# A change to a kernel

A Trainium2 kernel in raw Bass. Each change is traced through the code before it is run; then its result is given, and at the end why.

## The inputs

From the reference program:

~~~python
kernel_name = 'mk_perceiver_d1_seqx_r4_7192e1'
~~~

The reference program's inputs, by name, type and shape:

~~~text
x: float32 [8, 64, 256]
ctx_1024: float32 [8, 1601, 256]
L0_xattn_Wq: float32 [256, 256]
L0_xattn_bq: float32 [256]
L0_xattn_Wk: float32 [256, 256]
L0_xattn_bk: float32 [256]
L0_xattn_Wv: float32 [256, 256]
L0_xattn_bv: float32 [256]
L0_xattn_Wo: float32 [256, 256]
L0_xattn_bo: float32 [256]
L0_attn_Wq: float32 [256, 256]
L0_attn_bq: float32 [256]
L0_attn_Wk: float32 [256, 256]
L0_attn_bk: float32 [256]
L0_attn_Wv: float32 [256, 256]
L0_attn_bv: float32 [256]
L0_ffn_centroids: float32 [8, 256]
L0_ffn_routing_bias: float32 [8]
L0_ffn_Wfc_r: float32 [8, 1024, 256]
L0_ffn_Wproj_r: float32 [8, 256, 1024]
L0_ffn_Wfc_sh: float32 [2, 1024, 256]
L0_ffn_Wproj_sh: float32 [2, 256, 1024]
~~~

## The kernel

This version passes the check below. Parts that the changes do not touch are left out, as marked.

~~~python
from contextlib import ExitStack
import concourse.bass as bass
from concourse import mybir
ALU = mybir.AluOpType
ACT = mybir.ActivationFunctionType
AX_X = mybir.AxisListType.X
F32 = mybir.dt.float32
F32R = mybir.dt.float32r
U32 = mybir.dt.uint32
P = 128
D = 256
C = D // P
B, SQ, KV = 8, 64, 1601
T = B // 2
N = B * SQ
F = 1024
J = F // P
SHARED, ROUTED, TOP = 2, 8, 2
KT = -(-KV // P)
KREM = KV - (KT - 1) * P
BANK = 512
SCH = -(-KV // BANK)
TG = -(-KT // 4)
STEP_W = C * P + D
EPS = 1e-5
SCALE = 1.0 / 16.0
MASKED = -3.0e38
OVER = (TOP * N - ROUTED) // P
SLOTS = ROUTED + OVER
RING = 4
LEAD = 3
HALF = N // 2
UNITS = 2 * SHARED * J
XWQT, XWKT, XWVT, XWO, AWQ, AWK, AWVT = range(7)
XBQ, XBK, XBV, ABQ, ABK, CENT = range(6)
NCOLS = CENT + ROUTED
EARLY_W = (5, 0, 0)
def scols(ch):
    return slice(ch * BANK, min(KV, (ch + 1) * BANK))
def plan():
    order = []
    for t in range(T - 1):
        c = t - 1
        chain = (lambda *names: [(name, c) for name in names]) if c >= 0 else (lambda *names: [])
        early = EARLY_W[t]
        order += [("T", t, 0), ("T", t, 1), *([("xn3T", c - 1)] if c >= 1 else []), ("T", t, 2), *chain("mixT"),
                  ("T", t, 3), *chain("proj", "norm2"), *([("x_bias", )] if t == 0 else []),
                  *([("W", t, 0, early)] if early else []),
                  ("S", t + 1, 0), *chain("xn2T"), ("S", t + 1, 1), *chain("tq"), ("S", t + 1, 2),
                  *chain("sc", "exp2"), ("S", t + 1, 3), *chain("v"), ("exp", t + 1, 0), ("exp", t + 1, 1),
                  ("W", t, early, early + 2), *chain("probT"), ("exp", t + 1, 2), ("exp", t + 1, 3),
                  ("W", t, early + 2, early + 4), *chain("z", "norm3"), ("W", t, early + 4, KT)]
    t, c = T - 1, T - 2
    order += [("T", t, 0), ("T", t, 1), ("xn3T", c - 1), ("T", t, 2), ("mixT", c), ("T", t, 3), ("proj", c),
              ("norm2", c), ("split", 0), ("W", t, 0, 3), ("split", 1), ("W", t, 3, 5), ("split", 2), ("xn2T", c),
              ("W", t, 5, 7), ("split", 3), ("tq", c), ("W", t, 7, 9), ("sc", c), ("exp2", c), ("split", 4),
              ("W", t, 9, 10), ("v", c), ("lead", 0), ("split", 5), ("W", t, 10, 11), ("lead", 1),
              ("W", t, 11, KT), ("split", 6), ("probT", c), ("lead", 2), ("split", 7), ("unit", 0),
              ("mixT", t), ("z", c), ("unit", 1),
              ("proj", t), ("norm3", c),
              ("unit", 2), ("norm2", t), ("split", 8), ("unit", 3), ("xn3T", c), ("xn2T", t),
              ("split", 9), ("unit", 4), ("tq", t), ("split", 10), ("unit", 5), ("sc", t), ("split", 11), ("unit", 6),
              ("exp2", t), ("v", t), ("unit", 7), ("split", 12), ("split", 13), ("probT", t), ("route", 0),
              ("unit", 8), ("split", 14), ("z", t), ("route", 1), ("unit", 9), ("norm3", t), ("split", 15),
              ("route", 2), ("unit", 10), ("xn3T", t), ("unit", 11), ("route", 3), ("sigmoid", ),
              ("top2", ), ("indices", ),
              ("unit", 12), ("hot", ), ("choices", ), ("unit", 13), ("unit", 14), ("unit", 15), ("rank", ),
              ("place", ), ("place_experts", ), ("unit", 16), ("place_rows", ), ("place_tokens", ),
              ("unit", 17), ("tables", ), ("unit", 18), ("gap", ), ("unit", 19), ("gates", ), ("unit", 20),
              ("unit", 21), ("unit", 22), ("unit", 23), ("shared_out", 0)]
    order += [("unit", 24), ("slot_down", 0), ("unit", 25), ("unit", 26), ("slot_down", 1), ("unit", 27),
              ("unit", 28), ("slot_rows", ), ("unit", 29), ("unit", 30), ("unit", 31), ("shared_out", 1)]
    return order
def build(nc, x_d, ctx_d, ctxT_d, squares_d, cols_d, rows_d, experts_d, out_d, slot_x_d, notes_d, results_d):
    with ExitStack() as whole:
        def sb(name, shape, dt=F32, stack=whole):
            return stack.enter_context(nc.sbuf_tensor(name, shape, dt))
        def sem(name):
            return whole.enter_context(nc.semaphore(name))
# ... lines 80 to 89 left out
        rows = sb("rows", [P, 2 * D + ROUTED])
        vecs = sb("vecs", [P, 2 * C])
        xs = sb("xs", [P, T, D])
# ... lines 93 to 118 left out
        before = sb("before", [P, T, ROUTED])
# ... lines 120 to 124 left out
        after = sb("after", [P, OVER, ROUTED])
# ... lines 126 to 147 left out
            squares = sb("squares", [P, 7, C, D + 1], F32, phase1)
            aq = sb("aq", [P, C, D], F32, phase1)
            wvo = sb("wvo", [P, C, D], F32, phase1)
            a2 = sb("a2", [P, C, D], F32, phase1)
            bcast = sb("bcast", [P, 3, C, P], F32, phase1)
            wrow = sb("wrow", [P, 2, D + 1], F32, phase1)
            product = sb("product", [P, D], F32, phase1)
            qT = sb("qT", [P, C, N], F32, phase1)
            prob = sb("prob", [P, KV], F32, phase1)
            probT = sb("probT", [P, KT, P], F32, phase1)
            mix = sb("mix", [P, D], F32, phase1)
            mixT = sb("mixT", [P, C, P], F32, phase1)
            xn2T = sb("xn2T", [P, C, P], F32, phase1)
            tq = sb("tq", [P, C, P], F32, phase1)
# ... lines 162 to 164 left out
            sm = sb("sm", [P, P], F32, phase1)
# ... lines 166 to 190 left out
        psum = whole.enter_context(nc.psum_tensor("psum", [P, 8 * BANK], F32))
        def bank(b, lo=0, n=BANK):
            return psum[:, b * BANK + lo:b * BANK + lo + n]
        PT = 4
        PO = 6
        CHAIN = 7
        def chain_bank(t):
            return CHAIN if t < T - 1 else PT + 1
        x_in, query_squares_in, squares_in, cols_in, rows_in = (
            sem("x_in"), sem("query_squares_in"), sem("squares_in"), sem("cols_in"), sem("rows_in"))
        ctx_in = [sem("ctx0_in"), sem("ctx1_in")]
        ctxT_in = [[sem("ctxT0_start_in"), sem("ctxT0_rest_in")], [sem("ctxT1_start_in"), sem("ctxT1_rest_in")]]
        raw_in = [sem("raw0_in"), sem("raw1_in")]
        ring_in = [sem(f"ring{b}_in") for b in range(RING)]
        xrow_in, notes_in = [sem(f"xrow{b}_in") for b in range(RING)], sem("notes_in")
        consts = sem("consts")
        pool_own, dve_own = sem("pool_own"), sem("dve_own")
        bcast_ready = sem("bcast_ready")
        fold_ps, fold_act, fold_dve = sem("fold_ps"), sem("fold_act"), sem("fold_dve")
        var_ready, rstd_ready = sem("var_ready"), sem("rstd_ready")
        xn1_ready, xT_ps, xT_sb, q_ps, q_sb = (
            sem("xn1_ready"), sem("xT_ps"), sem("xT_sb"), sem("q_ps"), sem("q_sb"))
        scores_ps, nb_ready, exp_done = sem("scores_ps"), sem("nb_ready"), sem("exp_done")
        probT_ps, probT_act, probT_dve = sem("probT_ps"), sem("probT_act"), sem("probT_dve")
        pv_ps, mix_ready, mixT_ps, mixT_sb = sem("pv_ps"), sem("mix_ready"), sem("mixT_ps"), sem("mixT_sb")
# ... lines 216 to 242 left out
        H_BANKS = (0, 1, 4)
        SHARED_BANK = 2
        SLOT_OUT_BANKS, SLOT_X_BANK = (4, 6), 5
        ROUTE_BANK, RANK_BANK = 6, 7
        ORDER = plan()
        NORMS = {item: 2 + n for n, item in enumerate(item for item in ORDER if item[0] in ("proj", "z"))}
        def unit_at(n):
            return (n // J) % SHARED, n % J, n // (SHARED * J)
        block = whole.enter_context(nc.Block())
        @block.sync
        def _(sp):
            sp.dma_start(squares[:, 0:2], squares_d[:, 0:2]).then_inc(query_squares_in, 16)
            sp.dma_start(xs[:, :, :], x_d.rearrange("(t p) d -> p t d", p=P)).then_inc(x_in, 16)
            sp.dma_start(cols[:, :, :], cols_d.rearrange("(c p) n -> p c n", p=P)).then_inc(cols_in, 16)
            def load_ctxT(t):
                if t >= 2:
                    sp.wait_ge(scores_ps, SCH * (t - 1))
                for half, s in enumerate((slice(0, 2 * BANK), slice(2 * BANK, KV))):
                    sp.dma_start(ctxT[t % 2][:, :, :, s],
                                 ctxT_d[2 * t:2 * t + 2, :, s].rearrange("b (c p) k -> p b c k", p=P)
                                 ).then_inc(ctxT_in[t % 2][half], 16)
            def load_ctx(t):
                if t >= 2:
                    sp.wait_ge(pv_ps, t - 1)
                for b in range(2):
                    sp.dma_start(ctx[t % 2][:, b, 0:KT - 1, :],
                                 ctx_d[2 * t + b, 0:(KT - 1) * P].rearrange("(k p) d -> p k d", p=P)
                                 ).then_inc(ctx_in[t % 2], 16)
                    sp.dma_start(ctx[t % 2][0:KREM, b, KT - 1, :],
                                 ctx_d[2 * t + b, (KT - 1) * P:KV]).then_inc(ctx_in[t % 2], 16)
            load_ctxT(0)
            sp.dma_start(squares[:, 2:7], squares_d[:, 2:7]).then_inc(squares_in, 16)
            sp.dma_start(rows[:, :], rows_d.partition_broadcast(P)).then_inc(rows_in, 16)
            load_ctx(0)
            load_ctxT(1)
            for t in range(1, T - 1):
                load_ctxT(t + 1)
                load_ctx(t)
            load_ctx(T - 1)
            sp.dma_start(raw[0][:, :, :], experts_d[0]).then_inc(raw_in[0], 16)
            sp.wait_ge(pv_ps, T - 1)
            sp.wait_ge(scores_ps, SCH * (T - 1))
            sp.dma_start(raw[1][:, :, :], experts_d[1]).then_inc(raw_in[1], 16)
            sp.wait_ge(consts, 7)
# ... lines 287 to 289 left out
            def load(b, expert):
                sp.dma_start(ring[b][:, :, :], experts_d[bass.ds(expert + SHARED, 1)].rearrange("e p j w -> p (e j) w")
                             ).then_inc(ring_in[b], 16)
# ... lines 293 to 300 left out
            def load_rows(b, slot):
                sp.dma_start(xrow[:, b, :], slots_x[:, bass.ds(slot, 1), :].rearrange("p s d -> p (s d)")
                             ).then_inc(xrow_in[b], 16)
# ... lines 304 to 310 left out
            def feed(b, slot):
                expert = sp.value_load(expert_of[0:1, bass.ds(slot, 1)], min_val=0, max_val=ROUTED - 1)
                sp.wait_ge(xrowT_ps, slot - RING + 1)
                load_rows(b, slot)
                sp.wait_ge(slot_hidden_ps, 2 * (slot - RING) + 2)
                sp.wait_ge(dlo_ready, 2 * (slot - RING) + 2)
                load(b, expert)
# ... lines 318 to 331 left out
        def _(pool):
            own = [0]
            def link(ins):
                own[0] += 1
                ins.then_inc(pool_own, 1)
                pool.wait_ge(pool_own, own[0])
# ... lines 338 to 394 left out
            for slot in range(SLOTS):
                pool.wait_ge(y_rows_ready, slot + 3)
                pool.indirect_dma_start(out=results_d,
                                        out_offset=bass.IndirectOffsetOnAxis(ap=result_row[:, slot:slot + 1], axis=0),
                                        in_=y_rows[:, slot, :], in_offset=None).then_inc(y_rows_out, 16)
        @block.tensor
        def _(pe):
            def mm(out, lhsT, rhs, first, last):
                return pe.matmul(out, lhsT, rhs, start=first, stop=last)
            def fold(b, left, right):
                for m in range(C):
                    for k in range(C):
                        ins = mm(bank(b, m * D, D), squares[:, left, k, m * P:(m + 1) * P],
                                 squares[:, right, k, 0:D], k == 0, k == C - 1)
                ins.then_inc(fold_ps, 1)
            def fold_vec(b, at, left, col):
                for m in range(C):
                    for k in range(C):
                        ins = mm(bank(b, at + m, 1), squares[:, left, k, m * P:(m + 1) * P],
                                 cols[:, k, col:col + 1], k == 0, k == C - 1)
                return ins
            def fold_row(b, spread, right):
                for k in range(C):
                    ins = mm(bank(b, 0, D + 1), bcast[:, spread, k, :], squares[:, right, k, :], k == 0, k == C - 1)
                return ins
            pe.wait_ge(query_squares_in, 16)
            fold(0, XWQT, XWKT)
            pe.wait_ge(cols_in, 16)
            fold_vec(1, D + 1, XWKT, XBQ)
            pe.wait_ge(bcast_ready, 1)
            fold_row(1, 0, XWQT).then_inc(fold_ps, 1)
            pe.wait_ge(consts, 7)
            pe.wait_ge(xn1_ready, T)
            for t in range(T):
# ... lines 429 to 431 left out
                if t % 2 == 1:
                    ins.then_inc(xT_ps, 1)
            pe.wait_ge(fold_act, 1)
            for t in range(T):
                pe.wait_ge(xT_sb, t // 2 + 1)
# ... lines 437 to 441 left out
                if t % 2 == 1:
                    ins.then_inc(q_ps, 1)
            def scores(t, ch):
                if t % 2 == 0 and ch == 0:
                    pe.wait_ge(q_sb, t // 2 + 1)
                if t == 0 and ch == 0:
                    pe.wait_ge(fold_act, 1)
                    pe.wait_ge(fold_dve, 1)
                if ch % 2 == 0:
                    pe.wait_ge(ctxT_in[t % 2][ch // 2], 16 * (t // 2 + 1))
                if t >= 1:
                    pe.wait_ge(exp_done, SCH * (t - 1) + ch + 1)
                s = scols(ch)
                for c in range(C):
                    for b in range(2):
                        ins = mm(psum[b * SQ:(b + 1) * SQ, s], qT[:, c, t * P + b * SQ:t * P + (b + 1) * SQ],
                                 ctxT[t % 2][:, b, c, s], c == 0, c == C - 1)
                ins.then_inc(scores_ps, 1)
            def transpose_probs(t, g):
                if g == 0:
                    pe.wait_ge(exp_done, SCH * (t + 1))
                if g == 0 and t >= 1:
                    pe.wait_ge(probT_act, 3 * t - 1)
                elif g == 1 and t >= 1:
                    pe.wait_ge(probT_act, 3 * t)
                elif g == 2:
                    pe.wait_ge(probT_act, 3 * t + 1)
                elif g == 3:
                    pe.wait_ge(probT_dve, t + 1)
                for k in range(4 * g, min(4 * g + 4, KT)):
                    r = P if k < KT - 1 else KREM
                    ins = pe.transpose(bank(PT + g % 2, (k % 4) * P, P)[0:r, :],
                                       prob[:, k * P:k * P + r], ident[:, :])
                ins.then_inc(probT_ps, 1)
            def weigh(t, k0, k1):
                if k0 == 0:
                    pe.wait_ge(ctx_in[t % 2], 64 * (t // 2 + 1))
                    if t == 0:
                        pe.wait_ge(fold_dve, 4)
                    pe.wait_ge(probT_act, 3 * (t + 1))
                    pe.wait_ge(probT_dve, t + 1)
                    if t >= 1:
                        pe.wait_ge(mix_ready, t)
                for k in range(k0, k1):
                    r = P if k < KT - 1 else KREM
                    for b in range(2):
                        ins = mm(bank(PO, 0, D)[b * SQ:(b + 1) * SQ, :], probT[0:r, k, b * SQ:(b + 1) * SQ],
                                 ctx[t % 2][0:r, b, k, :], k == 0, k == KT - 1)
                if k1 == KT:
                    ins.then_inc(pv_ps, 1)
            def chain_mixT(t):
                pe.wait_ge(mix_ready, t + 1)
                if 1 <= t < T - 1:
                    pe.wait_ge(xn3T_sb, t)
                for c in range(C):
                    ins = pe.transpose(bank(chain_bank(t), c * P, P), mix[:, c * P:(c + 1) * P], ident[:, :])
                ins.then_inc(mixT_ps, 1)
            def chain_proj(t):
                pe.wait_ge(mixT_sb, t + 1)
                if t == 0:
                    pe.wait_ge(fold_act, 2)
                for c in range(C):
                    ins = mm(bank(chain_bank(t), 0, D), mixT[:, c, :], wvo[:, c, :], c == 0, c == C - 1)
                ins.then_inc(proj_ps, 1)
            def chain_xn2T(t):
                pe.wait_ge(xn2_ready, t + 1)
                for c in range(C):
                    ins = pe.transpose(bank(chain_bank(t), c * P, P), xn[:, t, c * P:(c + 1) * P], ident[:, :])
                ins.then_inc(xn2T_ps, 1)
            def chain_tq(t):
                pe.wait_ge(xn2T_sb, t + 1)
                if t == 0:
                    pe.wait_ge(fold_act, 3)
                for m in range(C):
                    for k in range(C):
# ... lines 517 to 519 left out
            def chain_scores(t):
                pe.wait_ge(tq_sb, C * (t + 1))
                for c in range(C):
                    ins = mm(bank(chain_bank(t), 0, P), tq[:, c, :], xn2T[:, c, :], c == 0, c == C - 1)
                ins.then_inc(sc2_ps, 1)
            def chain_v(t):
                pe.wait_ge(sm_ready, t + 1)
                for c in range(C):
                    ins = mm(bank(chain_bank(t), 0, D), xn2T[:, c, :], squares[:, AWVT, c, 0:D], c == 0, c == C - 1)
                ins.then_inc(v_ps, 1)
            def chain_prob2T(t):
                pe.wait_ge(prob2_ready, t + 1)
                pe.wait_ge(v_sb, t + 1)
                pe.transpose(bank(chain_bank(t), 0, P), prob2[:, :], ident[:, :]).then_inc(prob2T_ps, 1)
            def chain_z(t):
                pe.wait_ge(prob2T_sb, t + 1)
                mm(bank(chain_bank(t), 0, D), prob2T[:, :], v2[:, :], True, True).then_inc(z_ps, 1)
            def chain_xn3T(t):
                pe.wait_ge(xn3_ready, t + 1)
                for c in range(C):
                    ins = pe.transpose(bank(chain_bank(t), c * P, P), xn[:, t, c * P:(c + 1) * P], ident[:, :])
                ins.then_inc(xn3T_ps, 1)
            for ch in range(SCH):
                scores(0, ch)
            pe.wait_ge(squares_in, 16)
            for m in range(C):
                for k in range(C):
                    ins = mm(bank(PT, m * D, D), squares[:, XWVT, k, m * P:(m + 1) * P],
                             squares[:, XWO, k, 0:D], k == 0, k == C - 1)
            ins.then_inc(fold_ps, 1)
            for m in range(C):
                for k in range(C):
                    ins = mm(bank(PT + 1, m * D, D), squares[:, AWQ, k, m * P:(m + 1) * P],
                             squares[:, AWK, k, 0:D], k == 0, k == C - 1)
            ins.then_inc(fold_ps, 1)
            pe.wait_ge(q_sb, 2)
            for k in range(C):
                mm(bank(PO, 0, D), bcast[:, 1, k, :], squares[:, XWO, k, 0:D], k == 0, k == C - 1)
            fold_vec(PO, D, AWK, ABQ)
            pe.wait_ge(bcast_ready, 3)
            fold_row(CHAIN, 2, AWQ).then_inc(fold_ps, 1)
            pe.wait_ge(fold_act, 3)
            def route(t):
                pe.wait_ge(xn3T_sb, t + 1)
                for c in range(C):
                    ins = mm(bank(ROUTE_BANK, t * ROUTED, ROUTED), xT[:, c, t * P:(t + 1) * P],
                             cols[:, c, CENT:CENT + ROUTED], c == 0, c == C - 1)
                ins.then_inc(route_ps, 1)
            def ranks():
                pe.wait_ge(chosen_ready, 1)
                mm(bank(RANK_BANK, 0, T * ROUTED), tri[:, :], chosen[:, :, :].rearrange("p t e -> p (t e)"),
                   True, False)
                mm(bank(RANK_BANK, 0, T * ROUTED), ones[:, :], before[:, :, :].rearrange("p t e -> p (t e)"),
                   False, True)
                mm(bank(RANK_BANK, T * ROUTED, ROUTED), ones[:, :], total[:, :], True, True).then_inc(rank_ps, 1)
            def hidden(n, tok):
                w, j, _ = unit_at(n)
# ... lines 577 to 597 left out
            def unit_hidden(n):
                if n >= LEAD:
                    pe.wait_ge(gelu_done, n - LEAD + 1)
                e, j, half = unit_at(n)
                pe.wait_ge(xl_ready, 2 * (half + 1))
                pe.wait_ge(wlo_ready, J * e + j + 1)
                hidden(n, slice(half * HALF, (half + 1) * HALF))
            def unit(n):
                unit_down(n)
                if n + LEAD < UNITS:
                    unit_hidden(n + LEAD)
            def slot_rows(b, n):
                pe.wait_ge(xrow_in[b], 16 * n)
                for c in range(C):
                    ins = pe.transpose(bank(SLOT_X_BANK, c * P, P), xrow[:, b, c * P:(c + 1) * P], ident[:, :])
                ins.then_inc(xrowT_ps, 1)
            mine = {"T": transpose_probs, "S": scores, "W": weigh, "mixT": chain_mixT, "proj": chain_proj,
                    "xn2T": chain_xn2T, "tq": chain_tq, "sc": chain_scores, "v": chain_v,
                    "probT": chain_prob2T, "z": chain_z, "xn3T": chain_xn3T, "lead": unit_hidden,
                    "unit": unit, "route": route, "rank": ranks, "slot_rows": lambda: slot_rows(0, 1)}
            for what, *args in ORDER:
                if what in mine:
                    mine[what](*args)
            def slot_hidden(b, half):
                for j in range(4 * half, 4 * half + 4):
                    for c in range(C):
                        ins = mm(bank(H_BANKS[half], (j % 4) * P, P), ring[b][:, j, c * P:(c + 1) * P],
                                 xrowT[:, c, :], c == 0, c == C - 1)
                ins.then_inc(slot_hidden_ps, 1)
            def slot_start(slot, b, n):
                pe.wait_ge(ring_in[b], 16 * n)
                pe.wait_ge(xrowT_sb, slot + 1)
                slot_hidden(b, 0)
# ... lines 631 to 660 left out
        def _(act):
# ... lines 662 to 677 left out
            def exps(t, ch):
                act.wait_ge(nb_ready, t + 1)
                s = scols(ch)
                act.activation(prob[:, s], psum[:, s], ACT.Exp, bias=nb[:, :], accum_out=lsum[:, t % 2, ch:ch + 1]
                               ).then_inc(exp_done, 1)
            def probT_copy(t, g):
                if g == 1:
                    return
                act.wait_ge(probT_ps, TG * t + g + 1)
                if g == TG - 1:
                    ins = act.activation(probT[0:KREM, KT - 1, :], bank(PT + g % 2, 0, P)[0:KREM, :], ACT.Copy)
                else:
                    ins = act.activation(probT[:, 4 * g:4 * g + 4, :].rearrange("p k n -> p (k n)"),
                                         bank(PT + g % 2), ACT.Copy)
                ins.then_inc(probT_act, 1)
            def xn2T_copy(t):
                act.wait_ge(xn2T_ps, t + 1)
                act.activation(xn2T[:, :, :].rearrange("p c n -> p (c n)"), bank(chain_bank(t), 0, D), ACT.Copy
                               ).then_inc(xn2T_sb, 1)
            def tq_copy(t):
                act.wait_ge(tq_ps, t + 1)
                for c in range(C):
                    act.activation(tq[:, c, :], bank(chain_bank(t), c * P, P), ACT.Identity,
                                   bias=vecs[:, C + c:C + c + 1]).then_inc(tq_sb, 1)
            def exp2(t):
                act.wait_ge(nb2_ready, t + 1)
                act.activation(prob2[:, :], sm[:, :], ACT.Exp, bias=nb2[:, :], accum_out=lsum2[:, :]
                               ).then_inc(prob2_ready, 1)
            def prob2T_copy(t):
                act.wait_ge(prob2T_ps, t + 1)
                act.activation(prob2T[:, :], bank(chain_bank(t), 0, P), ACT.Copy).then_inc(prob2T_sb, 1)
            def xn3T_copy(t):
                tok = slice(t * P, (t + 1) * P)
                act.wait_ge(xn3T_ps, t + 1)
                act.activation(xT[:, :, tok], bank(chain_bank(t), 0, D).rearrange("p (c n) -> p c n", c=C), ACT.Copy
                               ).then_inc(xn3T_sb, 1)
                act.wait_ge(xn3T_sb, t + 1)
                act.activation(xh[:, :, tok], xT[:, :, tok], ACT.Copy).then_inc(xh_ready, 1)
            def split_high(j, w):
                act.activation(whi[w][:, j, :], raw[w][:, j, :], ACT.Copy).then_inc(whi_ready, 1)
# ... lines 718 to 726 left out
            def stage(n):
# ... lines 728 to 732 left out
                if n >= LEAD:
                    act.wait_ge(down_ps, n - LEAD + 1)
                act.activation(hhi[:, n % LEAD, :], hraw[:, n % LEAD, :], ACT.Copy).then_inc(hhi_ready, 1)
            def unit(n):
                if n + LEAD < UNITS:
                    stage(n + LEAD)
            def route():
                act.wait_ge(rz_ready, 2)
                act.activation(sg[:, :, :, :].rearrange("p a t e -> p (a t e)"),
                               rz[:, :, :, :].rearrange("p a t e -> p (a t e)"), ACT.Exp, scale=-1.0
                               ).then_inc(sig_ready, 1)
            def gates():
                act.wait_ge(gap_ready, 1)
                act.activation(gap[:, :], gap[:, :], ACT.Tanh, scale=0.5).then_inc(tanh_done, 1)
            def split_down(b, half):
                steps = slice(4 * half, 4 * half + 4)
                act.activation(dhi[b % 2][:, steps, :], ring[b][:, steps, C * P:STEP_W], ACT.Copy
                               ).then_inc(dhi_ready, 1)
            def first_split_down(half):
                act.wait_ge(ring_in[0], 16)
                split_down(0, half)
            for ch in range(SCH):
                exps(0, ch)
            act.wait_ge(fold_ps, 3)
            act.activation(wvo[:, :, :].rearrange("p c d -> p (c d)"), bank(PT), ACT.Copy).then_inc(fold_act, 1)
            act.wait_ge(fold_ps, 4)
            act.activation(a2[:, :, :].rearrange("p c d -> p (c d)"), bank(PT + 1), ACT.Copy, scale=SCALE
                           ).then_inc(fold_act, 1)
            mine = {"T": probT_copy, "exp": exps, "xn2T": xn2T_copy, "tq": tq_copy, "exp2": exp2,
                    "probT": prob2T_copy, "xn3T": xn3T_copy, "split": split, "unit": unit,
                    "lead": stage, "sigmoid": route, "gates": gates,
                    "slot_down": first_split_down}
            for what, *args in ORDER:
                if what in mine:
                    mine[what](*args)
            def slot_features(slot, half):
                act.wait_ge(slot_hidden_ps, 2 * slot + half + 1)
                act.activation(slot_h[:, half, :], bank(H_BANKS[half]), ACT.Gelu).then_inc(slot_gelu, 1)
                act.wait_ge(slot_gelu, 2 * slot + half + 1)
                act.activation(slot_hhi[:, half, :], slot_h[:, half, :], ACT.Copy).then_inc(slot_hhi_ready, 1)
            def slot_step(slot, b, n, last=False):
                slot_features(slot, 1)
# ... lines 775 to 788 left out
        def _(dve):
            own = [0]
            def link(ins):
                own[0] += 1
                ins.then_inc(dve_own, 1)
                dve.wait_ge(dve_own, own[0])
            def stats_of(t):
                link(dve.bn_stats(stats[:, t, :], xs[:, t, :]))
                link(dve.bn_aggr(mv[:, t, :], stats[:, t, :]))
                dve.tensor_scalar(veps[:, t:t + 1], mv[:, t, 1:2], EPS, None, ALU.add).then_inc(var_ready, 1)
            def norm(t, ready):
                dve.wait_ge(rstd_ready, ready)
                return dve.tensor_scalar(xn[:, t, :], xs[:, t, :], mv[:, t, 0:1], rstd[:, t:t + 1],
                                         ALU.subtract, ALU.mult)
            def q_dot_bk(out, t, attention):
                return dve.tensor_tensor_reduce(product[:, :], xn[:, t, :], wrow[:, attention, 0:D], 1.0,
                                                wrow[:, attention, D:D + 1], ALU.mult, ALU.add, out)
            dve.wait_ge(x_in, 16)
            for t in range(T):
                ins = dve.bn_stats(stats[:, t, :], xs[:, t, :])
            link(ins)
            for t in range(T):
                ins = dve.bn_aggr(mv[:, t, :], stats[:, t, :])
            link(ins)
            dve.tensor_scalar(veps[:, :], mv[:, :, 1], EPS, None, ALU.add).then_inc(var_ready, 1)
            dve.wait_ge(consts, 7)
            dve.wait_ge(cols_in, 16)
            for n, col in enumerate((XBK, XBV, ABK)):
                for c in range(C):
                    ins = dve.tensor_scalar(bcast[:, n, c, :], ones[:, :], cols[:, c, col:col + 1], None, ALU.mult)
                ins.then_inc(bcast_ready, 1)
            dve.wait_ge(rstd_ready, 1)
            for t in range(T):
                dve.tensor_scalar(xn[:, t, :], xs[:, t, :], mv[:, t, 0:1], rstd[:, t:t + 1],
                                  ALU.subtract, ALU.mult).then_inc(xn1_ready, 1)
            dve.wait_ge(fold_ps, 2)
            dve.tensor_scalar(wrow[:, 0, :], bank(1, 0, D + 1), SCALE, None, ALU.mult)
            dve.tensor_scalar(vecs[:, 0:C], bank(1, D + 1, C), SCALE, None, ALU.mult).then_inc(fold_dve, 1)
            dve.wait_ge(fold_dve, 1)
            for t in range(T):
                link(q_dot_bk(cq[:, t:t + 1], t, 0))
            def max_chunk(t, ch):
                dve.wait_ge(scores_ps, SCH * t + ch + 1)
                ins = dve.tensor_reduce(cmax[:, ch:ch + 1], psum[:, scols(ch)], AX_X, ALU.max)
                if ch == SCH - 1:
                    link(ins)
                    link(dve.tensor_reduce(small[:, 0:1], cmax[:, :], AX_X, ALU.max))
                    link(dve.tensor_tensor(small[:, 1:2], small[:, 0:1], cq[:, t:t + 1], ALU.add))
                    if t >= 1:
                        dve.wait_ge(exp_done, SCH * t)
                    dve.tensor_tensor(nb[:, :], cq[:, t:t + 1], small[:, 1:2], ALU.subtract).then_inc(nb_ready, 1)
            for ch in range(SCH):
                max_chunk(0, ch)
            dve.wait_ge(fold_ps, 5)
            dve.wait_ge(rows_in, 16)
            dve.tensor_tensor(mix[:, :], bank(PO, 0, D), rows[:, 0:D], ALU.add).then_inc(fold_dve, 1)
            dve.tensor_scalar(vecs[:, C:2 * C], bank(PO, D, C), SCALE, None, ALU.mult).then_inc(fold_dve, 1)
            dve.tensor_scalar(wrow[:, 1, :], bank(CHAIN, 0, D + 1), SCALE, None, ALU.mult).then_inc(fold_dve, 1)
            def x_bias():
                dve.wait_ge(fold_dve, 2)
                for t in range(T):
                    ins = dve.tensor_tensor(xs[:, t, :], xs[:, t, :], mix[:, :], ALU.add)
                link(ins)
            def probT_copy(t, g):
                if g == 1:
                    dve.wait_ge(probT_ps, TG * t + g + 1)
                    dve.tensor_copy(probT[:, 4 * g:4 * g + 4, :].rearrange("p k n -> p (k n)"),
                                    bank(PT + g % 2)).then_inc(probT_dve, 1)
            def mix_scale(t):
                dve.wait_ge(exp_done, SCH * (t + 1))
                link(dve.tensor_reduce(small[:, 2:3], lsum[:, t % 2, :], AX_X, ALU.add))
                link(dve.reciprocal(linv[:, 0:1], small[:, 2:3]))
                dve.wait_ge(pv_ps, t + 1)
                dve.tensor_scalar(mix[:, :], bank(PO, 0, D), linv[:, 0:1], None, ALU.mult).then_inc(mix_ready, 1)
            def mixT_copy(t):
                dve.wait_ge(mixT_ps, t + 1)
                dve.tensor_copy(mixT[:, :, :].rearrange("p c n -> p (c n)"), bank(chain_bank(t), 0, D)
                                ).then_inc(mixT_sb, 1)
            def x1_add(t):
                dve.wait_ge(proj_ps, t + 1)
                dve.tensor_tensor(xs[:, t, :], bank(chain_bank(t), 0, D), xs[:, t, :], ALU.add).then_inc(x1_ready, 1)
            def norm2(t):
                norm(t, NORMS["proj", t]).then_inc(xn2_ready, 1)
            def c2_dot(t):
                dve.wait_ge(xn2_ready, t + 1)
                dve.wait_ge(fold_dve, 4)
                q_dot_bk(c2[:, :], t, 1).then_inc(c2_sb, 1)
# ... lines 876 to 883 left out
            def v_copy(t):
                dve.wait_ge(v_ps, t + 1)
                dve.tensor_tensor(v2[:, :], bank(chain_bank(t), 0, D), rows[:, D:2 * D], ALU.add).then_inc(v_sb, 1)
# ... lines 887 to 894 left out
            def norm3(t):
                norm(t, NORMS["z", t]).then_inc(xn3_ready, 1)
                dve.wait_ge(xn3_ready, t + 1)
                link(dve.tensor_tensor(xs[:, t, :], xs[:, t, :], xn[:, t, :], ALU.add))
            def split_x(t):
                tok = slice(t * P, (t + 1) * P)
                dve.wait_ge(xh_ready, t + 1)
                dve.tensor_tensor(xl[:, :, tok], xT[:, :, tok], xh[:, :, tok].bitcast(F32), ALU.subtract
                                  ).then_inc(xl_ready, 1)
            def x1_stats(t):
                x1_add(t)
                dve.wait_ge(x1_ready, t + 1)
                stats_of(t)
            def weigh(t, k0, k1):
                if k1 == KT:
                    mix_scale(t)
            def split_low(q, j, w):
                dve.wait_ge(whi_ready, q + 1)
                dve.tensor_tensor(wlo[w][:, j, :], raw[w][:, j, :], whi[w][:, j, :].bitcast(F32), ALU.subtract
                                  ).then_inc(wlo_ready, 1)
            def stage(n):
                dve.wait_ge(hhi_ready, n + 1)
                dve.tensor_tensor(hlo[:, n % LEAD, :], hraw[:, n % LEAD, :], hhi[:, n % LEAD, :].bitcast(F32),
                                  ALU.subtract).then_inc(hlo_ready, 1)
            def unit(n):
                if n + LEAD < UNITS:
                    stage(n + LEAD)
            def route():
                dve.wait_ge(route_ps, T)
                z = bank(ROUTE_BANK, 0, T * ROUTED).rearrange("p (t e) -> p t e", t=T)
                dve.tensor_copy(rz[:, 0, :, :], z).then_inc(rz_ready, 1)
                dve.tensor_tensor(rz[:, 1, :, :], z,
                                  rows[:, 2 * D:2 * D + ROUTED].unsqueeze(1).to_broadcast([P, T, ROUTED]),
                                  ALU.add).then_inc(rz_ready, 1)
            def top2():
                dve.wait_ge(sig_ready, 1)
                sgf = sg[:, :, :, :].rearrange("p a t e -> p (a t e)")
                link(dve.tensor_scalar(sgf, sgf, 1.0, None, ALU.add))
                link(dve.reciprocal(sgf, sgf))
            def indices():
                for t in range(T):
                    ins = dve.max(top8[:, t, :], sg[:, 1, t, :])
                link(ins)
                for t in range(T):
                    ins = dve.max_index(idx8[:, t, :], top8[:, t, :], sg[:, 1, t, :])
                link(ins)
            def mark():
                link(dve.tensor_copy(idxf[:, :, :], idx8[:, :, 0:TOP]))
                for k in range(TOP):
                    ins = dve.tensor_tensor(hot[:, k, :, :], iota8[:, :, :],
                                            idxf[:, :, k:k + 1].to_broadcast([P, T, ROUTED]), ALU.is_equal)
                link(ins)
            def choices():
                link(dve.tensor_tensor(chosen[:, :, :], hot[:, 0, :, :], hot[:, 1, :, :], ALU.add))
                for t in range(1, T):
                    link(dve.tensor_tensor(before[:, t, :], before[:, t - 1, :], chosen[:, t - 1, :], ALU.add))
                dve.tensor_tensor(total[:, :], before[:, T - 1, :], chosen[:, T - 1, :], ALU.add
                                  ).then_inc(chosen_ready, 1)
# ... lines 953 to 960 left out
            def place_experts():
                link(dve.tensor_tensor_scan(over[:, 1, :], ones8[:, :], over[:, 0, :], 0.0, ALU.mult, ALU.add))
                link(dve.tensor_tensor(over[:, 2, :], over[:, 1, :], over[:, 0, :], ALU.subtract))
                link(dve.tensor_scalar(base[:, 0, :], over[:, 2, :], ROUTED - 1.0, float(P), ALU.add, ALU.mult))
                link(dve.tensor_tensor(base[:, 1, :], iota128[:, :], base[:, 0, :], ALU.subtract))
            def place_rows():
                link(dve.tensor_scalar(first[:, :, :], rank[:, :, :], P - 0.5, None, ALU.is_lt))
                link(dve.tensor_tensor(first[:, :, :], first[:, :, :],
                                       base[:, 1, :].unsqueeze(1).to_broadcast([P, T, ROUTED]), ALU.mult))
                link(dve.tensor_tensor(row[:, :, :], rank[:, :, :],
                                       base[:, 0, :].unsqueeze(1).to_broadcast([P, T, ROUTED]), ALU.add))
                link(dve.tensor_tensor(row[:, :, :], row[:, :, :], first[:, :, :], ALU.add))
            def place_tokens():
                for k in range(TOP):
                    ins = dve.tensor_tensor(gat[:, k, :, :], hot[:, k, :, :], row[:, :, :], ALU.mult)
                link(ins)
                link(dve.tensor_reduce(rows_of_f[:, :, :], gat[:, :, :, :], AX_X, ALU.add))
                dve.tensor_copy(rows_of[:, :, :], rows_of_f[:, :, :]).then_inc(rows_of_ready, 1)
            def tables():
                link(dve.tensor_tensor(after[:, :, :], over[:, 1, :].unsqueeze(1).to_broadcast([P, OVER, ROUTED]),
                                       over_no[:, :, :], ALU.is_le))
                link(dve.tensor_reduce(expert_f[:, ROUTED:SLOTS], after[:, :, :], AX_X, ALU.add))
                link(dve.tensor_scalar(expert_f[:, ROUTED:SLOTS], expert_f[:, ROUTED:SLOTS], ROUTED - 1.0, None,
                                       ALU.min))
                dve.tensor_copy(expert_of[:, :], expert_f[:, :]).then_inc(expert_ready, 1)
# ... lines 986 to 992 left out
            def gates():
                dve.wait_ge(tanh_done, 1)
                for k in range(TOP):
                    ins = dve.tensor_scalar(notes[:, k, :, 1], gap[:, :], 0.5 - k, 0.5, ALU.mult, ALU.add)
                ins.then_inc(notes_ready, 1)
            def shared_out(half):
                dve.wait_ge(down_ps, SHARED * J * (half + 1))
                flat = xs[:, 2 * half:2 * half + 2, :].rearrange("p t d -> p (t d)")
                dve.tensor_tensor(flat, bank(SHARED_BANK + half), flat, ALU.add).then_inc(shared_read, 1)
            def rows_copy(n):
                dve.wait_ge(xrowT_ps, n)
                dve.tensor_copy(xrowT[:, :, :].rearrange("p c n -> p (c n)"), bank(SLOT_X_BANK, 0, D)
                                ).then_inc(xrowT_sb, 1)
            def split_down(slot, b, half):
                steps = slice(4 * half, 4 * half + 4)
                dve.wait_ge(dhi_ready, 2 * slot + half + 1)
                dve.tensor_tensor(dlo[b % 2][:, steps, :], ring[b][:, steps, C * P:STEP_W],
                                  dhi[b % 2][:, steps, :].bitcast(F32), ALU.subtract).then_inc(dlo_ready, 1)
            mine = {"T": probT_copy, "x_bias": x_bias, "S": max_chunk, "W": weigh, "mixT": mixT_copy, "proj": x1_stats,
                    "norm2": norm2, "norm3": norm3,
                    "tq": c2_dot, "sc": softmax2, "v": v_copy, "z": x2_add, "xn3T": split_x,
                    "split": lambda q: split_low(q, q % J, q // J % 2),
                    "unit": unit, "lead": stage, "sigmoid": route, "top2": top2,
                    "indices": indices, "hot": mark, "choices": choices, "place": place,
                    "place_experts": place_experts, "place_rows": place_rows, "place_tokens": place_tokens,
# ... lines 1018 to 1022 left out
            def low_features(slot, half):
                dve.wait_ge(slot_hhi_ready, 2 * slot + half + 1)
                dve.tensor_tensor(slot_hlo[:, half, :], slot_h[:, half, :], slot_hhi[:, half, :].bitcast(F32),
                                  ALU.subtract).then_inc(slot_hlo_ready, 1)
# ... lines 1027 to 1057 left out
def kernel(**inputs):
# ... lines 1059 to 1063 left out
    def up(w):
        return w.reshape(-1, J, P, C, P).transpose(0, 4, 1, 3, 2).reshape(-1, P, J, C * P)
    def down(w):
        return w.reshape(-1, D, J, P).transpose(0, 3, 2, 1)
    squares = np.stack([a["L0_xattn_Wq"].T, a["L0_xattn_Wk"].T, a["L0_xattn_Wv"].T, a["L0_xattn_Wo"],
                        a["L0_attn_Wq"], a["L0_attn_Wk"], a["L0_attn_Wv"].T])
    beside = np.stack([a["L0_xattn_bq"], a["L0_xattn_bk"], a["L0_xattn_bv"], a["L0_xattn_bo"],
                       a["L0_attn_bq"], a["L0_attn_bk"], a["L0_attn_bv"]])
    squares = np.concatenate([squares, beside[:, :, None]], axis=2)
# ... lines 1073 to 1087 left out
    args = [nc.dram_tensor(k, v.shape, mb.dt.from_np(v.dtype), kind="ExternalInput").ap() for k, v in arrays.items()]
    out = nc.dram_tensor("out_dram", (N, D), mb.dt.float32, kind="ExternalOutput").ap()
    slot_x = nc.dram_tensor("slot_x_dram", (SLOTS * P, D), mb.dt.float32, kind="Internal").ap()
    notes = nc.dram_tensor("notes_dram", (SLOTS * P, 2), mb.dt.float32, kind="Internal").ap()
    results = nc.dram_tensor("results_dram", (TOP * N + SLOTS * P, D), mb.dt.float32, kind="Internal").ap()
# ... lines 1093 to 1096 left out
~~~

## The check

Each version is built for the chip and then run in the instruction-level simulator with its race detector on. The run must end, and the outputs must be finite and agree with the reference within bounds. A version can fail by a data race, a semaphore race, a deadlock, NaN or inf, wrong values, a read of memory that it has not written, or a refusal by the build. The simulator fills memory that was never written with NaN and refuses most reads of bytes that still belong to an earlier tile.

## Change 1, to the kernel above

~~~diff
--- before.py
+++ after.py
@@ -34,7 +34,7 @@
 XWQT, XWKT, XWVT, XWO, AWQ, AWK, AWVT = range(7)
 XBQ, XBK, XBV, ABQ, ABK, CENT = range(6)
 NCOLS = CENT + ROUTED
-EARLY_W = (5, 0, 0)
+WARM = 8
 def scols(ch):
     return slice(ch * BANK, min(KV, (ch + 1) * BANK))
 def plan():
@@ -42,14 +42,16 @@
     for t in range(T - 1):
         c = t - 1
         chain = (lambda *names: [(name, c) for name in names]) if c >= 0 else (lambda *names: [])
-        early = EARLY_W[t]
         order += [("T", t, 0), ("T", t, 1), *([("xn3T", c - 1)] if c >= 1 else []), ("T", t, 2), *chain("mixT"),
-                  ("T", t, 3), *chain("proj", "norm2"), *([("x_bias", )] if t == 0 else []),
-                  *([("W", t, 0, early)] if early else []),
-                  ("S", t + 1, 0), *chain("xn2T"), ("S", t + 1, 1), *chain("tq"), ("S", t + 1, 2),
+                  ("T", t, 3), *chain("proj", "norm2")]
+        if t == 0:
+            order += [("W", 0, 0, KT), *[("S", 1, ch) for ch in range(SCH)], *[("exp", 1, ch) for ch in range(SCH)],
+                      ("folds", ), ("x_bias", )]
+            continue
+        order += [("S", t + 1, 0), *chain("xn2T"), ("S", t + 1, 1), *chain("tq"), ("S", t + 1, 2),
                   *chain("sc", "exp2"), ("S", t + 1, 3), *chain("v"), ("exp", t + 1, 0), ("exp", t + 1, 1),
-                  ("W", t, early, early + 2), *chain("probT"), ("exp", t + 1, 2), ("exp", t + 1, 3),
-                  ("W", t, early + 2, early + 4), *chain("z", "norm3"), ("W", t, early + 4, KT)]
+                  ("W", t, 0, 2), *chain("probT"), ("exp", t + 1, 2), ("exp", t + 1, 3),
+                  ("W", t, 2, 4), *chain("z", "norm3"), ("W", t, 4, KT)]
     t, c = T - 1, T - 2
     order += [("T", t, 0), ("T", t, 1), ("xn3T", c - 1), ("T", t, 2), ("mixT", c), ("T", t, 3), ("proj", c),
               ("norm2", c), ("split", 0), ("W", t, 0, 3), ("split", 1), ("W", t, 3, 5), ("split", 2), ("xn2T", c),
@@ -205,7 +207,7 @@
         xrow_in, notes_in = [sem(f"xrow{b}_in") for b in range(RING)], sem("notes_in")
         consts = sem("consts")
         pool_own, dve_own = sem("pool_own"), sem("dve_own")
-        bcast_ready = sem("bcast_ready")
+        bcast_ready, warm_ready, bias_row = sem("bcast_ready"), sem("warm_ready"), sem("bias_row")
         fold_ps, fold_act, fold_dve = sem("fold_ps"), sem("fold_act"), sem("fold_dve")
         var_ready, rstd_ready = sem("var_ready"), sem("rstd_ready")
         xn1_ready, xT_ps, xT_sb, q_ps, q_sb = (
@@ -251,8 +253,8 @@
         block = whole.enter_context(nc.Block())
         @block.sync
         def _(sp):
+            sp.dma_start(xs[:, :, :], x_d.rearrange("(t p) d -> p t d", p=P)).then_inc(x_in, 16)
             sp.dma_start(squares[:, 0:2], squares_d[:, 0:2]).then_inc(query_squares_in, 16)
-            sp.dma_start(xs[:, :, :], x_d.rearrange("(t p) d -> p t d", p=P)).then_inc(x_in, 16)
             sp.dma_start(cols[:, :, :], cols_d.rearrange("(c p) n -> p c n", p=P)).then_inc(cols_in, 16)
             def load_ctxT(t):
                 if t >= 2:
@@ -271,10 +273,10 @@
                     sp.dma_start(ctx[t % 2][0:KREM, b, KT - 1, :],
                                  ctx_d[2 * t + b, (KT - 1) * P:KV]).then_inc(ctx_in[t % 2], 16)
             load_ctxT(0)
+            load_ctx(0)
+            load_ctxT(1)
             sp.dma_start(squares[:, 2:7], squares_d[:, 2:7]).then_inc(squares_in, 16)
             sp.dma_start(rows[:, :], rows_d.partition_broadcast(P)).then_inc(rows_in, 16)
-            load_ctx(0)
-            load_ctxT(1)
             for t in range(1, T - 1):
                 load_ctxT(t + 1)
                 load_ctx(t)
@@ -417,6 +419,9 @@
                 for k in range(C):
                     ins = mm(bank(b, 0, D + 1), bcast[:, spread, k, :], squares[:, right, k, :], k == 0, k == C - 1)
                 return ins
+            pe.wait_ge(warm_ready, 1)
+            for _ in range(WARM):
+                mm(bank(CHAIN, 0, P), sm[:, :], sm[:, :], True, True)
             pe.wait_ge(query_squares_in, 16)
             fold(0, XWQT, XWKT)
             pe.wait_ge(cols_in, 16)
@@ -462,6 +467,7 @@
                     pe.wait_ge(exp_done, SCH * (t + 1))
                 if g == 0 and t >= 1:
                     pe.wait_ge(probT_act, 3 * t - 1)
+                    pe.wait_ge(fold_act, 3)
                 elif g == 1 and t >= 1:
                     pe.wait_ge(probT_act, 3 * t)
                 elif g == 2:
@@ -476,7 +482,7 @@
             def weigh(t, k0, k1):
                 if k0 == 0:
                     pe.wait_ge(ctx_in[t % 2], 64 * (t // 2 + 1))
-                    if t == 0:
+                    if t == 1:
                         pe.wait_ge(fold_dve, 4)
                     pe.wait_ge(probT_act, 3 * (t + 1))
                     pe.wait_ge(probT_dve, t + 1)
@@ -491,6 +497,8 @@
                     ins.then_inc(pv_ps, 1)
             def chain_mixT(t):
                 pe.wait_ge(mix_ready, t + 1)
+                if t == 0:
+                    pe.wait_ge(fold_dve, 4)
                 if 1 <= t < T - 1:
                     pe.wait_ge(xn3T_sb, t)
                 for c in range(C):
@@ -541,24 +549,26 @@
                 ins.then_inc(xn3T_ps, 1)
             for ch in range(SCH):
                 scores(0, ch)
-            pe.wait_ge(squares_in, 16)
-            for m in range(C):
+            def folds():
+                pe.wait_ge(squares_in, 16)
+                pe.wait_ge(probT_act, 3)
+                pe.wait_ge(probT_dve, 1)
+                for m in range(C):
+                    for k in range(C):
+                        ins = mm(bank(PT, m * D, D), squares[:, XWVT, k, m * P:(m + 1) * P],
+                                 squares[:, XWO, k, 0:D], k == 0, k == C - 1)
+                ins.then_inc(fold_ps, 1)
+                for m in range(C):
+                    for k in range(C):
+                        ins = mm(bank(PT + 1, m * D, D), squares[:, AWQ, k, m * P:(m + 1) * P],
+                                 squares[:, AWK, k, 0:D], k == 0, k == C - 1)
+                ins.then_inc(fold_ps, 1)
+                pe.wait_ge(mix_ready, 1)
                 for k in range(C):
-                    ins = mm(bank(PT, m * D, D), squares[:, XWVT, k, m * P:(m + 1) * P],
-                             squares[:, XWO, k, 0:D], k == 0, k == C - 1)
-            ins.then_inc(fold_ps, 1)
-            for m in range(C):
-                for k in range(C):
-                    ins = mm(bank(PT + 1, m * D, D), squares[:, AWQ, k, m * P:(m + 1) * P],
-                             squares[:, AWK, k, 0:D], k == 0, k == C - 1)
-            ins.then_inc(fold_ps, 1)
-            pe.wait_ge(q_sb, 2)
-            for k in range(C):
-                mm(bank(PO, 0, D), bcast[:, 1, k, :], squares[:, XWO, k, 0:D], k == 0, k == C - 1)
-            fold_vec(PO, D, AWK, ABQ)
-            pe.wait_ge(bcast_ready, 3)
-            fold_row(CHAIN, 2, AWQ).then_inc(fold_ps, 1)
-            pe.wait_ge(fold_act, 3)
+                    mm(bank(PO, 0, D), bcast[:, 1, k, :], squares[:, XWO, k, 0:D], k == 0, k == C - 1)
+                fold_vec(PO, D, AWK, ABQ)
+                pe.wait_ge(bcast_ready, 3)
+                fold_row(CHAIN, 2, AWQ).then_inc(fold_ps, 1)
             def route(t):
                 pe.wait_ge(xn3T_sb, t + 1)
                 for c in range(C):
@@ -611,7 +621,7 @@
                 for c in range(C):
                     ins = pe.transpose(bank(SLOT_X_BANK, c * P, P), xrow[:, b, c * P:(c + 1) * P], ident[:, :])
                 ins.then_inc(xrowT_ps, 1)
-            mine = {"T": transpose_probs, "S": scores, "W": weigh, "mixT": chain_mixT, "proj": chain_proj,
+            mine = {"T": transpose_probs, "S": scores, "folds": folds, "W": weigh, "mixT": chain_mixT, "proj": chain_proj,
                     "xn2T": chain_xn2T, "tq": chain_tq, "sc": chain_scores, "v": chain_v,
                     "probT": chain_prob2T, "z": chain_z, "xn3T": chain_xn3T, "lead": unit_hidden,
                     "unit": unit, "route": route, "rank": ranks, "slot_rows": lambda: slot_rows(0, 1)}
@@ -753,12 +763,13 @@
                 split_down(0, half)
             for ch in range(SCH):
                 exps(0, ch)
-            act.wait_ge(fold_ps, 3)
-            act.activation(wvo[:, :, :].rearrange("p c d -> p (c d)"), bank(PT), ACT.Copy).then_inc(fold_act, 1)
-            act.wait_ge(fold_ps, 4)
-            act.activation(a2[:, :, :].rearrange("p c d -> p (c d)"), bank(PT + 1), ACT.Copy, scale=SCALE
-                           ).then_inc(fold_act, 1)
-            mine = {"T": probT_copy, "exp": exps, "xn2T": xn2T_copy, "tq": tq_copy, "exp2": exp2,
+            def folds():
+                act.wait_ge(fold_ps, 3)
+                act.activation(wvo[:, :, :].rearrange("p c d -> p (c d)"), bank(PT), ACT.Copy).then_inc(fold_act, 1)
+                act.wait_ge(fold_ps, 4)
+                act.activation(a2[:, :, :].rearrange("p c d -> p (c d)"), bank(PT + 1), ACT.Copy, scale=SCALE
+                               ).then_inc(fold_act, 1)
+            mine = {"T": probT_copy, "exp": exps, "folds": folds, "xn2T": xn2T_copy, "tq": tq_copy, "exp2": exp2,
                     "probT": prob2T_copy, "xn3T": xn3T_copy, "split": split, "unit": unit,
                     "lead": stage, "sigmoid": route, "gates": gates,
                     "slot_down": first_split_down}
@@ -803,6 +814,7 @@
             def q_dot_bk(out, t, attention):
                 return dve.tensor_tensor_reduce(product[:, :], xn[:, t, :], wrow[:, attention, 0:D], 1.0,
                                                 wrow[:, attention, D:D + 1], ALU.mult, ALU.add, out)
+            dve.memset(sm[:, :], 0.0).then_inc(warm_ready, 1)
             dve.wait_ge(x_in, 16)
             for t in range(T):
                 ins = dve.bn_stats(stats[:, t, :], xs[:, t, :])
@@ -839,15 +851,16 @@
                     dve.tensor_tensor(nb[:, :], cq[:, t:t + 1], small[:, 1:2], ALU.subtract).then_inc(nb_ready, 1)
             for ch in range(SCH):
                 max_chunk(0, ch)
-            dve.wait_ge(fold_ps, 5)
-            dve.wait_ge(rows_in, 16)
-            dve.tensor_tensor(mix[:, :], bank(PO, 0, D), rows[:, 0:D], ALU.add).then_inc(fold_dve, 1)
-            dve.tensor_scalar(vecs[:, C:2 * C], bank(PO, D, C), SCALE, None, ALU.mult).then_inc(fold_dve, 1)
-            dve.tensor_scalar(wrow[:, 1, :], bank(CHAIN, 0, D + 1), SCALE, None, ALU.mult).then_inc(fold_dve, 1)
+            def folds():
+                dve.wait_ge(fold_ps, 5)
+                dve.wait_ge(rows_in, 16)
+                dve.tensor_tensor(product[:, :], bank(PO, 0, D), rows[:, 0:D], ALU.add).then_inc(bias_row, 1)
+                dve.tensor_scalar(vecs[:, C:2 * C], bank(PO, D, C), SCALE, None, ALU.mult).then_inc(fold_dve, 2)
+                dve.tensor_scalar(wrow[:, 1, :], bank(CHAIN, 0, D + 1), SCALE, None, ALU.mult).then_inc(fold_dve, 1)
             def x_bias():
-                dve.wait_ge(fold_dve, 2)
+                dve.wait_ge(bias_row, 1)
                 for t in range(T):
-                    ins = dve.tensor_tensor(xs[:, t, :], xs[:, t, :], mix[:, :], ALU.add)
+                    ins = dve.tensor_tensor(xs[:, t, :], xs[:, t, :], product[:, :], ALU.add)
                 link(ins)
             def probT_copy(t, g):
                 if g == 1:
@@ -1008,7 +1021,7 @@
                 dve.wait_ge(dhi_ready, 2 * slot + half + 1)
                 dve.tensor_tensor(dlo[b % 2][:, steps, :], ring[b][:, steps, C * P:STEP_W],
                                   dhi[b % 2][:, steps, :].bitcast(F32), ALU.subtract).then_inc(dlo_ready, 1)
-            mine = {"T": probT_copy, "x_bias": x_bias, "S": max_chunk, "W": weigh, "mixT": mixT_copy, "proj": x1_stats,
+            mine = {"T": probT_copy, "x_bias": x_bias, "folds": folds, "S": max_chunk, "W": weigh, "mixT": mixT_copy, "proj": x1_stats,
                     "norm2": norm2, "norm3": norm3,
                     "tq": c2_dot, "sc": softmax2, "v": v_copy, "z": x2_add, "xn3T": split_x,
                     "split": lambda q: split_low(q, q % J, q // J % 2),
~~~

### Trace

**Step 1. The hunks, in order.**
- `EARLY_W` goes; `WARM = 8` arrives.
- `plan()`: t=0 gives T(0,0..3), W(0,0,13), S(1,0..3), exp(1,0..3), folds, x_bias. t=1,2 use W splits 0-2, 2-4, 4-13.
- New semaphores `warm_ready`, `bias_row`.
- SP: xs goes before squares[0:2]; load_ctx(0) and load_ctxT(1) go before squares[2:7] and rows.
- PE: eight matmuls on `sm` into bank 7; T(t>=1,0) waits fold_act 3; weigh's fold_dve 4 wait moves from t=0 to t=1; chain_mixT(0) waits fold_dve 4.
- PE folds become a function: PT (4), PT+1 (5), PO (6), CHAIN (7); waits on q_sb 2 and a general fold_act 3 go.
- ACT folds become a function writing wvo and a2.
- DVE: memset of `sm`; folds become a function; the bias row goes to `product` instead of `mix`; vecs increments fold_dve by 2.
- The `mine` tables gain "folds".

**Step 2. Warm-up.** `dve.memset(sm[:, :], 0.0).then_inc(warm_ready, 1)` is DVE's first printed instruction and PE does `pe.wait_ge(warm_ready, 1)`, so the operands are zeros and not NaN. Shape [128,128] by [128,128] fp32 into 128 columns of bank 7 stays in one bank. Every one has start set, and no printed line reads bank 7 before `fold_row(CHAIN, ...)` restarts it. The unprinted q lines may use bank 7, but they are PE writes too, and the Trainium skill's PSUM page says matmuls complete in program order. The next writer of `sm` is softmax2 (partly left out), which follows PE's chain far later.

**Step 3. Does PE order still avoid a deadlock?** PE: scores(0,0..3) give scores_ps 4. DVE max_chunk(0) gives nb_ready 1; ACT exps give exp_done 4. T(0,0) waits exp_done 4, T(0,2) waits probT_act 1, T(0,3) waits probT_dve 1; ACT copies g=0,2,3 (probT_act 3), DVE g=1 (probT_dve 1). W(0) waits ctx_in[0] at 64: load_ctx(0) issues four DMAs of 16, with no wait before them on SP. Then pv_ps 1, DVE mix_scale(0), mix_ready 1.
S(1,ch) waits exp_done ch+1 and ctxT_in[1] at 16, both free. scores_ps reaches 8; DVE writes nb (exp_done 4 met), nb_ready 2; ACT exp(1) ends with exp_done 8. PE folds wait squares_in 16, probT_act 3, probT_dve 1, mix_ready 1, bcast_ready 3: all met by earlier items. ACT folds wait fold_ps 3 and 4, DVE folds fold_ps 5, from a count of 2. T(1,0) then waits exp_done 8, probT_act 2, fold_act 3: ACT's folds precede its T(1,0), so no cycle. SP's waits for the context loads and raw[1] are scores_ps 4, 8, 12 and pv_ps 1, 2, 3, each semaphore's counts raised in turn without needing later loads.

**Step 4. Is bank PT/PT+1 safe around the folds?** Before: T(0,2) used bank 4 and T(0,3) bank 5; their ACT reads are covered by probT_act 3, DVE's read of bank 5 (g=1) by probT_dve 1. After: ACT reads bank 4 into wvo (fold_act 2) and bank 5 into a2 (fold_act 3), and T(1,0) waits `fold_act, 3` before either bank is written again. T(1,1) comes behind it on the same queue. No collision left there.

**Step 5. The lost q_sb 2 wait.** Could ACT still be reading q from bank 6 or 7 when weigh(0) writes PO? The q lines on PE and the ACT lines 662-677 are left out. DVE's printed list, complete from its start through max_chunk, has no q copy, and GpSimd has no PSUM access, so the copies are ACT's. scores(0,0) already needs q_sb 1. exps(0) are followed by the probT copies, and ACT is strict FIFO per the skill's PSUM page; if the q copies stand in the prologue ahead of exps, probT_act 3 comes after them. scores(2,0) keeps its own q_sb 2 wait. The prologue position is likely, since the passing PE code had to meet q_sb 2 before fold_act 3 and ACT's folds there preceded the ORDER loop.

**Step 6. Bank PO.** weigh(0) ends in pv_ps 1; DVE reads into mix; PE folds overwrite after mix_ready 1. DVE then reads columns 0:256 into product and 256:258 into vecs. weigh(1,0,2) waits fold_dve 4 and mix_ready 1. The product read raises only bias_row: can fold_dve 4 pass without it? The wrow write follows on DVE, and besides, chain_proj(0) waits mixT_sb 1, raised after x_bias waited bias_row 1 and linked. That chain puts the read before weigh(1).

**Step 7. fold_dve counts.** Increments: 1 (vecs 0:C), 2 (vecs C:2C), 1 (wrow[1]) = 4. Printed waits: 1 on DVE and scores(0,0); 4 on weigh(1), chain_mixT(0) and c2_dot. The value 3 after vecs does not meet 4, and all increments come from one engine. An increment of 2 on a compute instruction is unusual: the skill's key constraints name "compute semaphores by 1". The skill does not say that a build refuses another amount, and it elsewhere describes only DMA excess. This stays a small refusal risk.

**Step 8. `product` instead of `mix`.** The q_dot_bk calls that wrote product were each linked. folds writes it, x_bias waits `bias_row, 1`, reads it four times and links the last. c2_dot(0), the next writer, comes later on DVE. mix_scale(0) running before folds is the reason mix could not hold the bias; mix now keeps tile 0's result until chain_mixT(0), and mix_scale(1) runs after DVE's wait on mixT_ps 1. xs gets its bias after xn1 was taken and before x1_add(0) in t=1.

**Step 9. Bank CHAIN.** fold_row writes bank 7; DVE reads 0:257 to wrow[1] and raises fold_dve to 4; chain_mixT(0) waits for that value before transposing into it. That is exactly the needed wait.

**Step 10. Moved readers.** wvo: chain_proj(0) waits fold_act 2. a2: chain_tq (partly left out) waits fold_act 3. vecs C:2C: tq_copy waits tq_ps 1, behind PE's fold_dve 4. rows: v_copy is after DVE's rows_in wait. bcast[:,1]: read before the bcast_ready 3 wait, but `xn1_ready, T` comes after all bcast writes on DVE. prob: ACT exp(1) writes it after waiting probT_ps 4, so the transposes have read it. probT: T(1) copies wait probT_ps 5, later than weigh(0).

**Step 11. Build side.** NORMS keeps its order (proj 0, z 0, proj 1, ...), so rstd counts hold. W(1) and W(2) cover 0-2, 2-4, 4-13, starting at k0=0 and ending at KT once. `ins` is assigned inside each folds. No SBUF tensor is added.

**Step 12. Weighing.** No certain fault was met. The riskiest new access is weigh(0) and the folds on PO without q_sb 2, closed by probT_act 3 behind ACT's FIFO, and the reuse of banks 4 and 5, closed by `pe.wait_ge(fold_act, 3)`. What remains is the increment by 2 and unseen lines. The forecast is that the version should pass.

Verdict before the run: it passes the check (chance of passing: 87 in 100).

### Result

The version passed the check.

## Why change 1 passed

A near version failed with a data race:

~~~text
PsumBankConflict: PSUM bank conflict (core 0): PE WRITE(psum) and the earlier DVE READ(psum) both use PSUM bank 7, partitions 0-31, and nothing orders them: the earlier instruction is DVE instruction #51 and engine PE is only synchronized with DVE instructions through #48.
Prior Instruction I-2520 : DVE TensorScalarPtr out=[dt.float32@wrow_set+257:[[514, 128], [1, 257]]] in=[dt.float32@psum_set+3584:[[4096, 128], [1, 257]], 0.0625] op0=AluOpType.mult reverse0=False op1=AluOpType.bypass reverse1=False apply_transpose=False is_tensor_scalar_addr=False is_scalar_tensor_tensor=False is_tensor_tensor_scan=False negate_second_output=False  update:S[fold_dve]++1
[cut]
~~~

From that version to this one:

~~~diff
--- before.py
+++ after.py
@@ -498,4 +498,6 @@
             def chain_mixT(t):
                 pe.wait_ge(mix_ready, t + 1)
+                if t == 0:
+                    pe.wait_ge(fold_dve, 4)
                 if 1 <= t < T - 1:
                     pe.wait_ge(xn3T_sb, t)
~~~

The near version broke at PSUM bank 7. PE's `fold_row(CHAIN, 2, AWQ)` writes it. DVE's `dve.tensor_scalar(wrow[:, 1, :], bank(CHAIN, 0, D + 1), ...)` reads columns 0 to 256 and takes `fold_dve` from 3 to 4. The next PE writer is `chain_mixT(0)`, since `chain_bank(0)` is 7.

The old kernel had `fold_dve` 4 awaited in `weigh` at t == 0, ahead of that transpose. The change moves this wait to t == 1, but `("mixT", 0)` precedes `("W", 1, 0, 2)` on PE. The two added lines in `chain_mixT` restore the order.

The near version lacks exactly those lines. Its message names the pair: PE's write and the DVE read I-2520, `wrow_set+257` from `psum_set+3584` (7 x 512), DVE instruction #51, with PE synchronized only through #48. Counting back over the vecs and product writes, #48 is likely the `nb` write of tile 1, which PE learns of through `exp_done` 8. `mix_ready` 1 and `fold_act` 3 say nothing of #51.

The rule is the PSUM page's: two engines on one bank and quadrant must be kept apart by a semaphore. The message shows that the checker enforces it.

On a chip. No chip run of this version is shown, and a pass in the simulator leaves that open.

The trace in hindsight. The forecast was right. Step 9 decided it: it pairs the 0:257 read of bank 7 with the wait for 4 in `chain_mixT(0)` and calls it exactly the needed wait, which the near run confirms. Step 7's sum 1 + 2 + 1 = 4 supports it. No step that bears on the result is false. Two side remarks are off: step 11 says that `ins` is assigned inside each `folds`, but only PE's `folds` uses `ins`, and step 2 calls `softmax2` partly left out, but its body is not printed at all. Step 12 ranks bank PO and banks 4 and 5 as riskiest; the near run shows a break at bank 7 instead, so the ranking missed it though the access was closed. The pass settles step 7's doubt: the build takes the increment of 2. Step 5 rests on left-out ACT lines (the q copies) and steps 2 and 10 partly on left-out `softmax2` and `chain_tq`; the pass agrees with them in the simulator only.

To carry over. When a semaphore wait is moved to a later use on an engine, list every access that it used to order on that engine's queue, and check that each one now issued before the new place, such as a transpose into a PSUM bank that DVE still reads, still stands behind a wait that covers it.
